# A change to a kernel

A Trainium2 kernel in Tile for eight cores. Each change is traced through the code before it is run; then its result is given, and at the end why.

## The inputs

From the reference program:

~~~python
kernel_name = 'mk_decoder_postln_d1_seqx_r8_25d5a0'
~~~

The reference program's inputs, by name, type and shape, before any split over the cores:

~~~text
x: bfloat16 [32, 128, 128]
ctx_1024: bfloat16 [32, 128, 128]
L0_attn_Wq: bfloat16 [128, 128]
L0_attn_bq: bfloat16 [128]
L0_attn_Wk: bfloat16 [128, 128]
L0_attn_bk: bfloat16 [128]
L0_attn_Wv: bfloat16 [128, 128]
L0_attn_bv: bfloat16 [128]
L0_xattn_Wq: bfloat16 [128, 128]
L0_xattn_Wk: bfloat16 [128, 128]
L0_xattn_Wv: bfloat16 [128, 128]
L0_xattn_Wo: bfloat16 [128, 128]
L0_ffn_gate_w: bfloat16 [8, 128]
L0_ffn_gate_b: bfloat16 [8]
L0_ffn_w1: bfloat16 [8, 128, 256]
L0_ffn_b1: bfloat16 [8, 256]
L0_ffn_w2: bfloat16 [8, 256, 128]
L0_ffn_b2: bfloat16 [8, 128]
~~~

## The kernel

This version passes the check below.

~~~python
import functools
from concourse import bass, mybir
from concourse.kernels.custom_comms.operand import DstId, remote_transfer
from concourse.libnrt import PhysicalAddress, get_dma_mask_from_physical, logical_to_physical_core_id
BF = mybir.dt.bfloat16
F32 = mybir.dt.float32
AF = mybir.ActivationFunctionType
OP = mybir.AluOpType
AX = mybir.AxisListType
PSUM = bass.MemoryType.PSUM
def input_shard_spec():
    ax = ("core_a", "core_b", "hbm")
    return {"x": (ax, None, None), "ctx_1024": (ax, None, None)}
@functools.cache
def route(arm_phys, logical, node):
    rank = logical % 8
    dst = logical_to_physical_core_id(logical - rank, node, trn_type="TRN2")
    return rank, PhysicalAddress.from_phys(dst), get_dma_mask_from_physical(arm_phys, dst)
class Bank:
    def __init__(self, shape, dt=F32):
        self.shape, self.dt, self.tile, self.users, self.first = shape, dt, None, [], None
    def __getitem__(self, k):
        return self.tile[k]
class Op:
    def __init__(self, engs, fn, deps, banks, cat):
        self.engs, self.fn, self.deps, self.banks, self.cat = engs, fn, deps, banks, cat
        self.succ, self.prio, self.eng, self.start, self.end = [], 0.0, None, None, None
LAT = {"PE": 200.0, "ACT": 190.0, "DVE": 130.0, "POOL": 110.0}
class Planner:
    def __init__(self, banks):
        self.ops, self.writers, self.avail, self.nbanks, self.boost = [], {}, {}, banks, 0.0
    def ready_at(self, key, t):
        self.avail[key] = t
    def op(self, engs, fn, r=(), w=(), cat=None):
        deps, at, banks = [], 0.0, []
        for k in r:
            deps += self.writers.get(k, [])
            at = max(at, self.avail.get(k, 0.0))
            assert k in self.writers or k in self.avail, k
        o = Op(engs, fn, deps, [k for k in dict.fromkeys((*r, *w)) if isinstance(k, Bank)], cat)
        o.at, o.boost = at, self.boost
        for d in deps:
            d.succ.append(o)
        for k in w:
            self.writers.setdefault(k, []).append(o)
        for b in o.banks:
            b.users.append(o)
            b.first = b.first or o
        self.ops.append(o)
        return o
    def lat(self, d, eng):
        if d.eng == eng:
            return 0.0 if eng == "PE" else 130.0
        return LAT[d.eng]
    def plan(self, caps):
        for o in reversed(self.ops):
            c = min(o.engs.values())
            o.prio = c + max([s.prio + LAT[next(iter(o.engs))] for s in o.succ], default=0.0)
        for o in self.ops:
            o.prio += o.boost
        free = {e: 0.0 for e in LAT}
        todo, done, live, cats = list(self.ops), [], 0, {}
        left = {}
        freed = []
        while todo:
            best = None
            for o in todo:
                if any(d.end is None for d in o.deps):
                    continue
                new = [b for b in o.banks if b.first is o]
                t0 = o.at
                if new:
                    if live + len(new) > self.nbanks:
                        continue
                    if o.cat in caps and cats.get(o.cat, 0) + len(new) > caps[o.cat]:
                        continue
                for e, c in o.engs.items():
                    t = max([free[e], t0] + [d.end + self.lat(d, e) for d in o.deps] + [b.free_at for b in new if hasattr(b, "free_at")])
                    key = (t, -o.prio) if len(o.engs) == 1 else (t + 0.5 * c, -o.prio)
                    if best is None or key[0] < best[0] - 1e-9 or (abs(key[0] - best[0]) <= 40.0 and o.prio > best[2].prio):
                        best = (key[0], t, o, e, c)
            if best is None:
                raise RuntimeError("no bank free: " + str([(o.cat, [len(b.users) for b in o.banks]) for o in todo[:6]]))
            _, t, o, e, c = best
            for p in todo:
                if p is o or e not in p.engs or p.prio <= o.prio + c or (len(p.engs) > 1 and len(o.engs) > 1):
                    continue
                if any(d.end is None for d in p.deps) or any(b.first is p for b in p.banks):
                    continue
                tp = max([free[e], p.at] + [d.end + self.lat(d, e) for d in p.deps])
                if tp < t + self.look * c:
                    t, o, c = tp, p, p.engs[e]
            o.eng, o.start, o.end = e, t, t + c
            free[e] = o.end
            todo.remove(o)
            done.append(o)
            for b in o.banks:
                if b.first is o:
                    live += 1
                    cats[o.cat] = cats.get(o.cat, 0) + 1
                    b.cat = o.cat
                if all(u.end is not None for u in b.users):
                    live -= 1
                    cats[b.cat] -= 1
        self.span = max(o.end for o in done)
        order = sorted(done, key=lambda o: (o.start, done.index(o)))
        out, t = [], 700.0
        pe = [o for o in order if o.eng == "PE"]
        pads = {}
        for o in pe:
            pads[o] = int(max(0.0, o.start - t - 60.0) // (self.pad if t > 4000.0 else 220.0))
            t = o.end
        return [(o, pads.get(o, 0)) for o in order]
def kernel(tc, ins, outs):
    nc = tc.nc
    out = outs[0]
    SC = 8.0 ** -0.5
    LIMIT = (60.0 / SC) ** 2 / 128.0
    with (
        tc.tile_pool(name="sb", bufs=1) as sb,
        tc.tile_pool(name="ps", bufs=7, space=PSUM) as psp,
        tc.tile_pool(name="jp", bufs=1, space=PSUM) as jp,
    ):
        nc.scalar.preload_act_table_set("natural_log_exp_and_others")
        cnt = [0]
        def T(shape, dt, name):
            cnt[0] += 1
            return sb.tile(shape, dt, name="%s_%d" % (name, cnt[0]))
        x = T([128, 2, 2, 128], BF, "x")
        w1s = T([128, 3, 128], BF, "w1s")
        bias1 = T([1, 3, 128], BF, "bias1")
        ctx = T([128, 4, 128], BF, "ctx")
        w2s = T([128, 4, 128], BF, "w2s")
        gw = T([8, 128], BF, "gw")
        b1n = T([16, 128], BF, "b1n")
        gb = T([1, 8], BF, "gb")
        b2 = T([8, 128], BF, "b2")
        w1 = T([128, 8, 256], BF, "w1")
        w2 = T([128, 8, 2, 128], BF, "w2")
        def row(ap):
            return ap.rearrange("(o d) -> o d", o=1)
        nc.sync.dma_start(x[:].rearrange("p t j d -> p t (j d)"), ins["x"].rearrange("(t b) (p j) d -> (b p) t (j d)", t=2, j=2))
        nc.scalar.dma_start(w1s[:, 1, :], ins["L0_attn_Wk"][:, :])
        nc.sync.dma_start(w1s[:, 0, :], ins["L0_attn_Wq"][:, :])
        nc.scalar.dma_start(w1s[:, 2, :], ins["L0_attn_Wv"][:, :])
        nc.sync.dma_start(w2s[:, 1, :], ins["L0_xattn_Wk"][:, :])
        nc.scalar.dma_start(w2s[:, 0, :], ins["L0_xattn_Wq"][:, :])
        nc.sync.dma_start(w2s[:, 2, :], ins["L0_xattn_Wv"][:, :])
        nc.scalar.dma_start(w2s[:, 3, :], ins["L0_xattn_Wo"][:, :])
        nc.sync.dma_start(ctx[:], ins["ctx_1024"].rearrange("b s d -> s b d"))
        nc.sync.dma_start(w1[:], ins["L0_ffn_w1"].rearrange("e d h -> d e h"))
        nc.sync.dma_start(w2[:], ins["L0_ffn_w2"].rearrange("e (t p) o -> p e t o", p=128))
        idf = T([128, 128], F32, "idf")
        nc.gpsimd.memset(idf[:], 0.0)
        nc.gpsimd.affine_select(out=idf[:], in_=idf[:], compare_op=OP.not_equal, fill=1.0, base=0, pattern=[[-1, 128]], channel_multiplier=1)
        for i, n in ((1, "bk"), (0, "bq"), (2, "bv")):
            nc.gpsimd.dma_start(bias1[:, i, :], row(ins["L0_attn_" + n][:]))
        nc.gpsimd.dma_start(gw[:], ins["L0_ffn_gate_w"][:, :])
        nc.gpsimd.dma_start(b1n[:], ins["L0_ffn_b1"].rearrange("e (t p) -> (e t) p", p=128))
        nc.gpsimd.dma_start(gb[:], row(ins["L0_ffn_gate_b"][:]))
        nc.gpsimd.dma_start(b2[:], ins["L0_ffn_b2"][:, :])
        idb0 = T([128, 256], BF, "idb0")
        nc.vector.memset(idb0[:], 0.0)
        ones = T([1, 128], BF, "ones")
        nc.vector.memset(ones[:], 1.0)
        eps = T([128, 1], F32, "eps")
        nc.vector.memset(eps[:], 1e-5)
        idb = T([128, 128], BF, "idb")
        nc.vector.tensor_copy(idb[:], idf[:])
        hm = T([128, 4], F32, "hm")
        nc.vector.tensor_reduce(out=hm[:], in_=idf[:].rearrange("p (g h d) -> p h g d", g=4, h=4), axis=AX.XY, op=OP.add)
        hif = T([128, 16], F32, "hif")
        hi = T([128, 16], BF, "hi")
        bm = T([128, 128], BF, "bm")
        ones2 = T([128, 128], BF, "ones2")
        nc.vector.memset(ones2[:], 1.0)
        onef = T([128, 128], F32, "onef")
        nc.vector.memset(onef[:], 1.0)
        va = T([128, 4, 16, 9], BF, "va")
        nc.vector.memset(va[:], 1.0)
        cm = T([128, 2, 64], BF, "cm")
        nc.gpsimd.memset(cm[:], 1.0)
        nc.gpsimd.affine_select(out=cm[:], in_=cm[:], compare_op=OP.is_ge, fill=0.0, base=0, pattern=[[1, 2], [2, 64]], channel_multiplier=-1)
        every = T([128, 2, 8, 256], BF, "every")
        nc.gpsimd.memset(every[:], 0.0)
        P = Planner(7)
        P.pad, P.look = 132.0, 0.6
        junk = jp.tile([128, 256], F32, name="junk")
        cur = [P]
        def op(*a, **k):
            return cur[0].op(*a, **k)
        for k, t in (("x", 2800), ("w1s", 3900), ("bias1", 4300), ("ctx", 5500), ("w2s", 5100), ("gw", 5200), ("b1n", 5700),
                     ("gb", 7500), ("b2", 7500), ("w1", 7400), ("w2", 10300), ("const", 1500), ("cm", 9000)):
            P.ready_at(k, float(t))
        flex = {"ACT": 264.0, "DVE": 331.0}
        def bank(shape, dt=F32):
            return Bank(shape, dt)
        def copy(e, dst, src, scale=None):
            if e == "ACT":
                if scale is None:
                    nc.scalar.copy(dst, src)
                else:
                    nc.scalar.activation(dst, src, AF.Copy, scale=scale)
            elif scale is None:
                nc.vector.tensor_copy(dst, src)
            else:
                nc.vector.tensor_scalar(out=dst, in0=src, scalar1=scale, scalar2=None, op0=OP.mult)
        def layernorm(src, sk, dst, dk, tg):
            st, mv = T([128, 2, 6], F32, "st"), T([128, 2, 2], F32, "mv")
            lv, rs = T([128, 2], F32, "lv"), T([128, 2], F32, "rs")
            for j in range(2):
                op({"DVE": 198.0}, lambda e, j=j: nc.vector.bn_stats(out=st[:, j, :], in_=src()[:, j, :]), [sk], [(tg, "st", j)])
            for j in range(2):
                op({"DVE": 76.0}, lambda e, j=j: nc.vector.bn_aggr(out=mv[:, j, :], in_=st[:, j, :]), [(tg, "st", j)], [(tg, "mv")])
            op({"ACT": 188.0}, lambda e: nc.scalar.activation(lv[:], mv[:, :, 1], AF.Ln, bias=eps[:]), [(tg, "mv")], [(tg, "lv")])
            op({"ACT": 95.0}, lambda e: nc.scalar.activation(rs[:], lv[:], AF.Exp, scale=-0.5), [(tg, "lv")], [(tg, "rs")])
            for j in range(2):
                op({"DVE": 319.0}, lambda e, j=j: nc.vector.tensor_scalar(out=dst(j), in0=src()[:, j, :], scalar1=mv[:, j, 0:1], scalar2=rs[:, j:j + 1], op0=OP.subtract, op1=OP.mult),
                   [(tg, "rs"), (tg, "mv"), sk], [(dk, j)])
        def mm(o, l, r, start, stop):
            nc.tensor.matmul(o, l, r, start=start, stop=stop, skip_group_check=True)
        half = [slice(64 * b, 64 * b + 64) for b in range(2)]
        x1 = T([128, 2, 2, 128], F32, "x1")
        x2 = T([128, 2, 2, 128], F32, "x2")
        x2T = T([128, 2, 256], BF, "x2T")
        x2L = T([128, 2, 256], BF, "x2L")
        qT = T([128, 2, 256], BF, "qT")
        kT = T([128, 512], BF, "kT")
        kBD = T([128, 4, 512], BF, "kBD")
        wT = T([128, 4, 128], BF, "wT")
        cT = T([128, 4, 128], BF, "cT")
        gT = T([128, 8], BF, "gT")
        b1T = T([128, 16], F32, "b1T")
        g8 = T([128, 2, 2, 8], F32, "g8")
        g8T = T([8, 2, 2, 128], BF, "g8T")
        y = [T([128, 2, 128], BF, "y") for _ in range(2)]
        def stage1(t):
            xT, ek, eq, kn, kv, qn = (T([128, 2, 128], BF, n) for n in ("xT", "ek", "eq", "kn", "kv", "qn"))
            kl, eqT, H = T([128, 128], BF, "kl"), T([128, 2, 128], BF, "eqT"), T([128, 2, 128], BF, "H")
            mx, sm, rc = (T([128, 2, 2], F32, n) for n in ("mx", "sm", "rc"))
            bx = bank([128, 2, 128], BF)
            def f(e):
                for j in range(2):
                    nc.tensor.transpose(bx[:, j, :], x[:, t, j, :], idb[:])
            op({"PE": 135.0}, f, ["x", "const"], [bx])
            op({"DVE": 198.0, "ACT": 264.0}, lambda e: copy(e, xT[:], bx[:]), [bx], [("xT", t)])
            bq = [bank([128, 3, 128]) for _ in range(2)]
            for j in range(2):
                q = bq[j]
                op({"PE": 215.0}, lambda e, q=q, j=j: mm(q[:].rearrange("p i d -> p (i d)"), xT[:, j, :], w1s[:].rearrange("p i d -> p (i d)"), True, False), [("xT", t), "w1s"], [q], "q")
                op({"PE": 215.0}, lambda e, q=q: mm(q[:].rearrange("p i d -> p (i d)"), ones[:], bias1[:].rearrange("o i d -> o (i d)"), False, True), ["bias1", "const", q], [q])
                op({"DVE": 331.0}, lambda e, q=q, j=j: nc.vector.tensor_reduce(out=mx[:, j, :], in_=q[:, 0:2, :], axis=AX.X, op=OP.max, negate=True), [q], [("mx", t, j)])
            for i, d, n in ((1, ek, "ek"), (0, eq, "eq")):
                for j in range(2):
                    op({"ACT": 344.0}, lambda e, i=i, j=j, d=d: nc.scalar.activation(d[:, j, :], bq[j][:, i, :], AF.Exp, bias=mx[:, j, i:i + 1], accum_out=sm[:, j, i:i + 1]),
                       [bq[j], ("mx", t, j)], [(n, t, j), ("sm", t, i)])
                op({"DVE": 81.0}, lambda e, i=i: nc.vector.reciprocal(rc[:, :, i], sm[:, :, i]), [("sm", t, i)], [("rc", t, i)])
            for j in range(2):
                op({"DVE": 163.0}, lambda e, j=j: nc.vector.tensor_scalar(out=kn[:, j, :], in0=ek[:, j, :], scalar1=rc[:, j, 1:2], scalar2=None, op0=OP.mult), [("ek", t, j), ("rc", t, 1)], [("kn", t)])
            op({"DVE": 135.0}, lambda e: nc.vector.tensor_tensor(out=kl[:], in0=kn[:, 0, :], in1=kn[:, 1, :], op=OP.add), [("kn", t)], [("kl", t)])
            for j in range(2):
                op({"DVE": 263.0}, lambda e, j=j: nc.vector.scalar_tensor_tensor(out=kv[:, j, :], in0=ek[:, j, :], scalar=rc[:, j, 1:2], in1=bq[j][:, 2, :], op0=OP.mult, op1=OP.mult),
                   [("ek", t, j), ("rc", t, 1), bq[j]], [("kv", t)])
                op({"DVE": 163.0}, lambda e, j=j: nc.vector.tensor_scalar(out=qn[:, j, :], in0=eq[:, j, :], scalar1=rc[:, j, 0:1], scalar2=None, op0=OP.mult), [("eq", t, j), ("rc", t, 0)], [("qn", t)])
            MG = [T([128, 2, 128], BF, "MG") for _ in range(2)]
            bh = bank([128, 2, 128])
            for b, s in enumerate(half):
                q = bank([128, 2, 128])
                op({"PE": 68.0}, lambda e, q=q, s=s: mm(q[:, 0, :], kl[s, :], kl[s, :], True, False), [("kl", t)], [q])
                def f(e, q=q, s=s):
                    for j in range(2):
                        mm(q[:, 1, :], kn[s, j, :], kv[s, j, :], False, j == 1)
                op({"PE": 135.0}, f, [("kn", t), ("kv", t), q], [q])
                op(flex, lambda e, q=q, b=b: copy(e, MG[b][:], q[:]), [q], [("MG", t, b)])
                op({"PE": 68.0}, lambda e, b=b: mm(bh[:, b, :], MG[b][:, 0, :], MG[b][:, 1, :], True, True), [("MG", t, b)], [bh])
            be = bank([128, 2, 128], BF)
            def f(e):
                for j in range(2):
                    nc.tensor.transpose(be[:, j, :], qn[:, j, :], idb[:])
            op({"PE": 135.0}, f, [("qn", t)], [be])
            op({"DVE": 198.0, "ACT": 264.0}, lambda e: copy(e, eqT[:], be[:]), [be], [("eqT", t)])
            op(flex, lambda e: copy(e, H[:], bh[:], 0.25), [bh], [("H", t)])
            po = bank([128, 2, 128])
            op({"PE": 133.0}, lambda e: mm(po[:].rearrange("p j d -> p (j d)"), idb[:], x[:, t].rearrange("p j d -> p (j d)"), True, False), ["x", "const", ("MG", t, 1)], [po])
            def f(e):
                for j in range(2):
                    for b, s in enumerate(half):
                        mm(po[s, j, :], eqT[:, j, s], H[:, b, :], False, j == 1)
            op({"PE": 170.0}, f, [("eqT", t), ("H", t), po], [po])
            layernorm(lambda: po, po, lambda j: x1[:, t, j, :], ("x1", t), ("a", t))
            bt = bank([128, 2, 128])
            for j in range(2):
                op({"PE": 135.0}, lambda e, j=j: nc.tensor.transpose(bt[:, j, :], x1[:, t, j, :], idf[:]), [(("x1", t), j)], [bt])
            x1T = T([128, 2, 2, 64], BF, "x1T")
            op(flex, lambda e: copy(e, x1T[:].rearrange("p b j q -> p j b q"), bt[:].rearrange("p j (b q) -> p j b q", b=2)), [bt], [("x1T", t)])
            bb = bank([128, 256])
            op({"PE": 133.0}, lambda e: mm(bb[:], wT[:, 0, :], x1T[:].rearrange("p b j q -> p (b j q)"), True, True), [("x1T", t), "wT"], [bb])
            op(flex, lambda e: copy(e, qT[:, t], bb[:]), [bb], [("qT", t)])
        def context():
            bw, bc = bank([128, 4, 128], BF), bank([128, 4, 128], BF)
            def f(e):
                for i in range(4):
                    nc.tensor.transpose(bw[:, i, :], w2s[:, i, :], idb[:])
            op({"PE": 268.0}, f, ["w2s", "const"], [bw])
            op({"ACT": 478.0, "DVE": 331.0}, lambda e: copy(e, wT[:], bw[:]), [bw], ["wT"])
            def f(e):
                for i in range(4):
                    nc.tensor.transpose(bc[:, i, :], ctx[:, i, :], idb[:])
            op({"PE": 268.0}, f, ["ctx", "const"], [bc])
            op({"ACT": 478.0, "DVE": 331.0}, lambda e: copy(e, cT[:], bc[:]), [bc], ["cT"])
            bk, bv, bs = bank([128, 512]), bank([128, 4, 128]), bank([128, 32], BF)
            op({"PE": 263.0}, lambda e: mm(bk[:], wT[:, 1, :], cT[:].rearrange("p b s -> p (b s)"), True, True), ["wT", "cT"], [bk])
            op({"ACT": 478.0}, lambda e: copy(e, kT[:], bk[:]), [bk], ["kT"])
            for t in range(2):
                for h in range(4):
                    sl = slice(256 * t, 256 * t + 256)
                    op({"DVE": 196.0}, lambda e, h=h, sl=sl: nc.vector.tensor_scalar(out=kBD[:, h, sl], in0=kT[:, sl], scalar1=hm[:, h:h + 1], scalar2=None, op0=OP.mult), ["kT"], [("kBD", t)])
            def f(e):
                for b in range(4):
                    mm(bv[:, b, :], cT[:, b, :], wT[:, 2, :], True, True)
            op({"PE": 268.0}, f, ["wT", "cT"], [bv])
            op({"ACT": 478.0}, lambda e: copy(e, va[:, :, :, 0:8].rearrange("p b h d -> p (b h) d"), bv[:].rearrange("p b (h d) -> p (b h) d", d=8)), [bv], ["va"])
            def f(e):
                nc.tensor.transpose(bs[:, 0:8], gw[:], idb[:8, :8])
                nc.tensor.transpose(bs[:, 8:24], b1n[:], idb[:16, :16])
            op({"PE": 80.0}, f, ["gw", "b1n", "const"], [bs])
            def f(e):
                copy(e, gT[:], bs[:, 0:8])
                copy(e, b1T[:], bs[:, 8:24])
            op({"ACT": 125.0, "DVE": 150.0}, f, [bs], ["gT", "b1T"])
        def check():
            bg, bt_, bu, bc = bank([128, 128]), bank([128, 512]), bank([128, 64]), bank([128, 1])
            gr, u, vmax, over = T([128, 128], BF, "gr"), T([128, 512], BF, "u"), T([128, 1], F32, "vmax"), T([128, 1], F32, "over")
            op({"DVE": 85.0}, lambda e: nc.vector.tensor_reduce(out=hif[:], in_=idf[:].rearrange("p (h d) -> p h d", d=8), axis=AX.X, op=OP.add), ["const"], ["hif"])
            op({"POOL": 300.0}, lambda e: nc.gpsimd.tensor_copy(bm[:].rearrange("p (h d) -> p h d", d=8), hif[:].unsqueeze(2).to_broadcast([128, 16, 8])), ["hif"], ["bm"])
            op({"POOL": 120.0}, lambda e: nc.gpsimd.tensor_copy(hi[:], hif[:]), ["hif"], ["hi"])
            op({"PE": 68.0}, lambda e: mm(bg[:], wT[:, 0, :], wT[:, 0, :], True, True), ["wT"], [bg])
            op({"DVE": 263.0}, lambda e: nc.vector.tensor_tensor(out=gr[:], in0=bg[:], in1=bm[:], op=OP.mult), [bg, "bm"], ["gr"])
            op({"PE": 263.0}, lambda e: mm(bt_[:], gr[:], kT[:], True, True), ["gr", "kT"], [bt_])
            op({"DVE": 658.0}, lambda e: nc.vector.tensor_tensor(out=u[:], in0=bt_[:], in1=kT[:], op=OP.mult), [bt_, "kT"], ["u"])
            def f(e):
                for b in range(4):
                    mm(bu[:, 16 * b:16 * b + 16], u[:, 128 * b:128 * b + 128], hi[:], True, True)
            op({"PE": 200.0}, f, ["u", "hi"], [bu])
            op({"DVE": 140.0}, lambda e: nc.vector.tensor_reduce(out=vmax[:], in_=bu[:], axis=AX.X, op=OP.max), [bu], ["vmax"])
            op({"DVE": 75.0}, lambda e: nc.vector.tensor_scalar(out=over[:], in0=vmax[:], scalar1=LIMIT, scalar2=None, op0=OP.is_gt), ["vmax"], ["over"])
            op({"PE": 120.0}, lambda e: mm(bc[:], onef[:], over[:], True, True), ["over", "const"], [bc])
            op({"DVE": 75.0}, lambda e: nc.vector.tensor_copy(flag[:], bc[:]), [bc], ["flag"])
            op({"POOL": 100.0}, share, ["flag"], ["flags"])
            op({"DVE": 75.0}, lambda e: nc.vector.tensor_reduce(out=most[:], in_=flags[:], axis=AX.XY, op=OP.max), ["flags", (("y", 0), 0)], ["most"])
            op({"DVE": 75.0}, lambda e: nc.vector.tensor_copy(seen[:], most[:]), ["most"], ["seen"])
        flag = T([128, 1], F32, "flag")
        flags = T([128, 8, 1], F32, "flags")
        most = T([128, 1], F32, "most")
        seen = T([128, 1], mybir.dt.int32, "seen")
        def share(e):
            cc.remote_dma_broadcast_einops(flags[:], flag[:], remote_sem=cc.sems[2], repeat="R p f -> S p R f")
            cc.wait_inc(cc.sems[2], 16, acquire=[flags[:]])
        def masks():
            mk, mq = T([128, 128], BF, "mk"), T([128, 128], BF, "mq")
            bt = bank([128, 128], BF)
            cmv = cm[:].rearrange("p j q -> p (j q)")
            op({"DVE": 135.0}, lambda e: nc.vector.tensor_scalar(out=mk[:], in0=cmv, scalar1=1.0, scalar2=1e9, op0=OP.subtract, op1=OP.mult), ["cm"], ["mk"])
            op({"PE": 68.0}, lambda e: nc.tensor.transpose(bt[:], cmv, idb[:]), ["cm", "const"], [bt])
            op({"DVE": 135.0}, lambda e: nc.vector.tensor_scalar(out=mq[:], in0=bt[:], scalar1=1.0, scalar2=1e9, op0=OP.subtract, op1=OP.mult), [bt], ["mq"])
            return mk, mq
        def attend_max(t, b, mk, mq, pav):
            bb = 2 * t + b
            cs = slice(128 * bb, 128 * bb + 128)
            qv = lambda s: qT[s, t, 128 * b:128 * b + 128]
            nm, dg = T([128, 16], F32, "nm"), T([128, 16, 128], BF, "dg")
            for G in range(4):
                s = slice(32 * G, 32 * G + 32)
                q = bank([128, 4, 128])
                def f(e, q=q, s=s):
                    mm(q[:], idb[:], mq[:].unsqueeze(1).to_broadcast([128, 4, 128]), True, False)
                    mm(q[:], qv(s), kBD[s, :, cs], False, True)
                op({"PE": 500.0}, f, ["mq", ("kBD", t), ("qT", t)], [q])
                op({"DVE": 598.0}, lambda e, q=q, G=G: nc.vector.tensor_reduce(out=nm[:, 4 * G:4 * G + 4], in_=q[:], axis=AX.X, op=OP.max, negate=True), [q], [("nm", bb)])
            op({"POOL": 3000.0}, lambda e: nc.gpsimd.tensor_tensor(out=dg[:], in0=idf[:].unsqueeze(1).to_broadcast([128, 16, 128]), in1=nm[:].unsqueeze(2).to_broadcast([128, 16, 128]), op=OP.mult), [("nm", bb)], [("dg", bb)])
            for G in range(4):
                s = slice(32 * G, 32 * G + 32)
                q = bank([128, 4, 128])
                at = T([128, 4, 128], BF, "at")
                def f(e, q=q, s=s, G=G):
                    mm(q[:], idb[:], mk[:].unsqueeze(1).to_broadcast([128, 4, 128]), True, False)
                    for h in range(4):
                        mm(q[:, h, :], kBD[s, h, cs], qv(s), False, False)
                    mm(q[:], ones2[:], dg[:, 4 * G:4 * G + 4, :], False, True)
                op({"PE": 800.0}, f, ["mk", ("dg", bb), ("kBD", t), ("qT", t)], [q])
                op({"ACT": 478.0}, lambda e, at=at, q=q: nc.scalar.activation(at[:], q[:], AF.Exp, scale=SC), [q], [("at", t, b, G)])
                def f(e, at=at, G=G):
                    for h in range(4):
                        mm(pav[:, 4 * G + h, :], at[:, h, :], va[:, bb, 4 * G + h, :], True, True)
                op({"PE": 200.0}, f, [("at", t, b, G), "va"], [pav])
        def attend(t, mks=None):
            bt = bank([128, 2, 128], BF)
            aoT = T([128, 2, 2, 64], BF, "aoT")
            for b in range(2):
                bb = 2 * t + b
                pav = bank([128, 16, 9])
                if mks is not None:
                    attend_max(t, b, *mks, pav)
                for gp in range(2 if mks is None else 0):
                    pg = [bank([128, 512]), bank([128, 512])]
                    def f(e, pg=pg, gp=gp, b=b, bb=bb):
                        for h in range(4):
                            for g in range(2):
                                s = slice(32 * (2 * gp + g), 32 * (2 * gp + g) + 32)
                                mm(pg[g][:, 128 * h:128 * h + 128], kBD[s, h, 128 * bb:128 * bb + 128], qT[s, t, 128 * b:128 * b + 128], True, True)
                    op({"PE": 290.0}, f, [("kBD", t), ("qT", t)], pg, "s")
                    for g in range(2):
                        G = 2 * gp + g
                        at = T([128, 4, 128], BF, "at")
                        k = ("at", t, b, G)
                        op({"ACT": 478.0}, lambda e, at=at, q=pg[g]: nc.scalar.activation(at[:].rearrange("p h q -> p (h q)"), q[:], AF.Exp, scale=SC), [pg[g]], [k])
                        def f(e, at=at):
                            if e == "POOL":
                                v = at[:].rearrange("p h (j q) -> p h j q", j=2)
                                nc.gpsimd.affine_select(out=v, in_=v, compare_op=OP.is_ge, fill=0.0, base=0, pattern=[[0, 4], [1, 2], [2, 64]], channel_multiplier=-1)
                            else:
                                nc.vector.tensor_tensor(out=at[:], in0=at[:], in1=cm[:].rearrange("p j q -> p (j q)").unsqueeze(1).to_broadcast([128, 4, 128]), op=OP.mult)
                        op({"POOL": 607.0} if G != 3 else {"DVE": 335.0}, f, [k, "cm"], [(k, "m")])
                        def f(e, at=at, G=G, pav=pav, bb=bb):
                            for h in range(4):
                                mm(pav[:, 4 * G + h, :], at[:, h, :], va[:, bb, 4 * G + h, :], True, True)
                        op({"PE": 120.0}, f, [(k, "m"), "va"], [pav], "v")
                rr, ao = T([128, 16], F32, "rr"), T([128, 16, 8], BF, "ao")
                op({"DVE": 165.0}, lambda e, rr=rr, pav=pav: nc.vector.reciprocal(rr[:], pav[:, :, 8]), [pav], [("rr", bb)])
                op({"DVE": 202.0}, lambda e, rr=rr, ao=ao, pav=pav: nc.vector.tensor_tensor(out=ao[:], in0=pav[:, :, 0:8], in1=rr[:].unsqueeze(2).to_broadcast([128, 16, 8]), op=OP.mult), [pav, ("rr", bb)], [("ao", bb)])
                op({"PE": 68.0}, lambda e, b=b, ao=ao: nc.tensor.transpose(bt[:, b, :], ao[:].rearrange("p h d -> p (h d)"), idb[:]), [("ao", bb)], [bt])
            op({"DVE": 198.0, "ACT": 264.0}, lambda e: copy(e, aoT[:].rearrange("p j b q -> p b j q"), bt[:].rearrange("p b (j q) -> p b j q", j=2)), [bt], [("aoT", t)])
            po = bank([128, 2, 128])
            op({"PE": 530.0}, lambda e: mm(po[:].rearrange("p j d -> p (j d)"), idf[:], x1[:, t].rearrange("p j d -> p (j d)"), True, False),
               [(("x1", t), 0), (("x1", t), 1), ("at", t, 1, 1)], [po])
            def f(e):
                for j in range(2):
                    mm(po[:, j, :], aoT[:, j].rearrange("p b q -> p (b q)"), wT[:, 3, :], False, j == 1)
            op({"PE": 135.0}, f, [("aoT", t), "wT", po], [po])
            layernorm(lambda: po, po, lambda j: x2[:, t, j, :], ("x2", t), ("b", t))
            bx = bank([128, 2, 128])
            for j in range(2):
                op({"PE": 135.0}, lambda e, j=j: nc.tensor.transpose(bx[:, j, :], x2[:, t, j, :], idf[:]), [(("x2", t), j)], [bx])
            op({"ACT": 264.0}, lambda e: copy(e, x2T[:, t], bx[:].rearrange("p j q -> p (j q)")), [bx], [("x2T", t)])
            op({"DVE": 335.0}, lambda e: nc.vector.tensor_tensor(out=x2L[:, t], in0=bx[:].rearrange("p j q -> p (j q)"), in1=x2T[:, t], op=OP.subtract), [bx, ("x2T", t)], [("x2L", t)])
        def gate(t):
            pl = bank([128, 2, 8])
            m8, d8, k8, e8, k8e = (T([128, 2, 8], F32, n) for n in ("m8", "d8", "k8", "e8", "k8e"))
            s8, r8, g8b = T([128, 2], F32, "s8"), T([128, 2], F32, "r8"), T([128, 2, 8], BF, "g8b")
            def f(e):
                for j in range(2):
                    js = slice(128 * j, 128 * j + 128)
                    mm(pl[:, j, :], ones[:], gb[:], True, False)
                    mm(pl[:, j, :], x2T[:, t, js], gT[:], False, False)
                    mm(pl[:, j, :], x2L[:, t, js], gT[:], False, True)
            op({"PE": 350.0}, f, [("x2T", t), ("x2L", t), "gT", "gb"], [pl])
            def f(e):
                for j in range(2):
                    nc.vector.max(out=m8[:, j, :], in_=pl[:, j, :])
            op({"DVE": 154.0}, f, [pl], [("m8", t)])
            op({"DVE": 85.0}, lambda e: nc.vector.tensor_tensor(out=d8[:], in0=pl[:], in1=m8[:, :, 0:1].to_broadcast([128, 2, 8]), op=OP.subtract), [pl, ("m8", t)], [("d8", t)])
            op({"DVE": 85.0}, lambda e: nc.vector.tensor_tensor(out=k8[:], in0=pl[:], in1=m8[:, :, 1:2].to_broadcast([128, 2, 8]), op=OP.is_ge), [pl, ("m8", t)], [("k8", t)])
            op({"ACT": 107.0}, lambda e: nc.scalar.activation(e8[:], d8[:], AF.Exp), [("d8", t)], [("e8", t)])
            op({"DVE": 85.0}, lambda e: nc.vector.tensor_reduce(out=s8[:], in_=e8[:], axis=AX.X, op=OP.add), [("e8", t)], [("s8", t)])
            op({"DVE": 85.0}, lambda e: nc.vector.tensor_tensor(out=k8e[:], in0=k8[:], in1=e8[:], op=OP.mult), [("e8", t), ("k8", t)], [("k8e", t)])
            op({"DVE": 81.0}, lambda e: nc.vector.reciprocal(r8[:], s8[:]), [("s8", t)], [("r8", t)])
            op({"DVE": 85.0}, lambda e: nc.vector.tensor_tensor(out=g8[:, t], in0=k8e[:], in1=r8[:].unsqueeze(2).to_broadcast([128, 2, 8]), op=OP.mult), [("k8e", t), ("r8", t)], [("g8", t)])
            op({"POOL": 150.0}, lambda e: nc.gpsimd.tensor_copy(g8b[:], g8[:, t]), [("g8", t)], [("g8b", t)])
            bg = bank([8, 2, 128], BF)
            def f(e):
                for j in range(2):
                    nc.tensor.transpose(bg[:, j, :], g8b[:, j, :], idb[:])
            op({"PE": 135.0}, f, [("g8b", t)], [bg])
            op({"DVE": 198.0, "ACT": 264.0}, lambda e: copy(e, g8T[:, t], bg[:]), [bg], [("g8T", t)])
        def experts(t):
            acc = bank([128, 2, 128])
            accv = lambda: acc[:].rearrange("p j d -> p (j d)")
            def f0(e):
                for j in range(2):
                    js = slice(128 * j, 128 * j + 128)
                    mm(acc[:, j, :], x2T[:, t, js], idb[:], j == 0, False)
                    mm(acc[:, j, :], x2L[:, t, js], idb[:], False, False)
            op({"PE": 270.0}, f0, [("x2T", t), ("x2L", t), ("g8", t)], [acc])
            def f(e):
                for j in range(2):
                    mm(acc[:, j, :], g8T[:, t, j, :], b2[:], False, False)
            op({"PE": 68.0}, f, [("g8T", t), "b2", acc], [acc])
            for ep in range(4):
                h = T([128, 2, 2, 256], BF, "h")
                yb = T([128, 2, 2, 128], BF, "yb")
                for e in range(2):
                    q = bank([128, 2, 256])
                    def f(_, q=q, E=2 * ep + e):
                        for i in range(2):
                            mm(q[:, i, :], w1[:, E, 128 * i:128 * i + 128], x2T[:, t], True, True)
                    op({"PE": 266.0}, f, [("x2T", t), "w1"], [q], "z")
                    for i in range(2):
                        m = 4 * ep + 2 * e + i
                        def f(eng, q=q, h=h, e=e, i=i, m=m):
                            if eng == "ACT":
                                nc.scalar.activation(h[:, e, i, :], q[:, i, :], AF.Relu, bias=b1T[:, m:m + 1])
                            else:
                                nc.vector.tensor_scalar(out=h[:, e, i, :], in0=q[:, i, :], scalar1=b1T[:, m:m + 1], scalar2=0.0, op0=OP.add, op1=OP.max)
                        op({"ACT": 358.0, "DVE": 391.0}, f, [q, "b1T"], [("h", t, ep, e)])
                yp = bank([128, 2, 2, 128])
                for e in range(2):
                    def f(_, yp=yp, h=h, e=e, E=2 * ep + e):
                        for j in range(2):
                            for i in range(2):
                                mm(yp[:, e, j, :], h[:, e, i, 128 * j:128 * j + 128], w2[:, E, i, :], i == 0, i == 1)
                    op({"PE": 266.0}, f, [("h", t, ep, e), "w2"], [yp], "y")
                op({"DVE": 602.0}, lambda _, yp=yp, yb=yb, ep=ep: nc.vector.tensor_tensor(out=yb[:], in0=yp[:], in1=g8[:, t, :, 2 * ep:2 * ep + 2].rearrange("p j e -> p e j").unsqueeze(3).to_broadcast([128, 2, 2, 128]), op=OP.mult),
                   [yp, ("g8", t)], [("yb", t, ep)])
                if ep < 3:
                    op({"POOL": 500.0}, lambda _, yb=yb: nc.gpsimd.tensor_tensor(out=yb[:, 0], in0=yb[:, 0], in1=yb[:, 1], op=OP.add), [("yb", t, ep)], [("ys", t, ep)])
                    op({"PE": 133.0}, lambda _, yb=yb: mm(accv(), idb[:], yb[:, 0].rearrange("p j d -> p (j d)"), False, False), [("ys", t, ep), acc], [acc])
                else:
                    def f(_, yb=yb):
                        for e in range(2):
                            mm(accv(), idb[:], yb[:, e].rearrange("p j d -> p (j d)"), False, e == 1)
                    op({"PE": 266.0}, f, [("yb", t, ep), acc], [acc])
            layernorm(lambda: acc, acc, lambda j: y[t][:, j, :], ("y", t), ("c", t))
            if cur[0] is P:
                op({"POOL": 300.0}, lambda e: send(t), [(("y", t), 0), (("y", t), 1)], [])
        outv = out.rearrange("(r t b) (p j) d -> t (b p) r (j d)", r=8, t=2, j=2)
        def send(t):
            for arm in tc.SwitchCoreId([mybir.EngineType.Pool], n=512):
                rank, pa, mask = route(arm.pa.phys, arm.logical, arm.node_id_4 & 1)
                cc.remote_dma_fused([
                    remote_transfer(
                        dst_ids=[DstId(rid=pa.rid, pnc=pa.pnc)],
                        dma_engine_mask=mask,
                        remote_sem=cc.sems[t].sem,
                        src=y[t][:].rearrange("p j d -> p (j d)"),
                        dst=every[:, t, rank],
                    )
                ])
                if rank == 0:
                    total = sum(bin(route(pp, ll, arm.node_id_4 & 1)[2]).count("1") for pp, ll in chip_of(arm))
                    cc.wait_inc(cc.sems[t], total, acquire=[every[:, t]])
            nc.sync.dma_start(outv[t], every[:, t])
        P.boost = 35000.0
        context()
        for t in range(2):
            P.boost = (50000.0, 30000.0)[t]
            stage1(t)
        for t in range(2):
            P.boost = (40000.0, 20000.0)[t]
            attend(t)
            gate(t)
        for t in range(2):
            P.boost = (10000.0, 0.0)[t]
            experts(t)
        P.boost = -5000.0
        check()
        order = P.plan({"s": 4, "z": 3, "y": 2})
        def emit(order):
            for o, pad in order:
                for _ in range(pad):
                    mm(junk[:], idb0[:, 0:128], idb0[:], True, True)
                for b in o.banks:
                    if b.tile is None:
                        b.tile = psp.tile(b.shape, b.dt, tag="ps", name="ps")
                o.fn(o.eng)
        E = mybir.EngineType
        with tc.collective(replica_groups=[list(range(8))], shared_outs=[every[:], flags[:]], sems=5) as cc:
            with tc.manual_schedule(engines={E.PE, E.Activation, E.DVE, E.Pool}):
                emit(order)
            found = nc.values_load(seen[0:1, :], min_val=0, max_val=1024)
            with tc.If(found > 0):
                S = Planner(7)
                S.pad, S.look = 1e9, 0.6
                cur[0] = S
                for k in ("cm", "const", "va", "wT", "gT", "b1T", "gb", "b2", "w1", "w2", *(("kBD", t) for t in range(2)), *(("qT", t) for t in range(2)),
                          *((("x1", t), j) for t in range(2) for j in range(2))):
                    S.ready_at(k, 0.0)
                mks = masks()
                for t in range(2):
                    attend(t, mks)
                    gate(t)
                    experts(t)
                emit(S.plan({"s": 4, "z": 3, "y": 2}))
                for t in range(2):
                    cc.remote_dma_broadcast_einops(every[:, t], y[t][:].rearrange("p j d -> p (j d)"), remote_sem=cc.sems[3 + t], repeat="R p f -> S p R f")
                    cc.wait_inc(cc.sems[3 + t], 16, acquire=[every[:, t]])
                for t in range(2):
                    nc.sync.dma_start(outv[t], every[:, t])
def chip_of(arm):
    node = arm.node_id_4 & 1
    return [(logical_to_physical_core_id(arm.logical + r, node, trn_type="TRN2"), arm.logical + r) for r in range(8)]
~~~

## The check

Each version is built for the chip and then run in the instruction-level simulator with its race detector on. The run must end, and the outputs must be finite and agree with the reference within bounds. A version can fail by a data race, a semaphore race, a deadlock, NaN or inf, wrong values, a read of memory that it has not written, or a refusal by the build. The simulator fills memory that was never written with NaN and refuses most reads of bytes that still belong to an earlier tile. Tile gives a tile its slot at its first write; tiles of one tag take their slots in the order in which the code first writes them, while other ready work may be reordered; a deadlock over slots is found when the kernel is built.

## Change 1, to the kernel above

~~~diff
--- before.py
+++ after.py
@@ -115,7 +115,7 @@
     nc = tc.nc
     out = outs[0]
     SC = 8.0 ** -0.5
-    LIMIT = (60.0 / SC) ** 2 / 128.0
+    LIMIT = -1.0 + 0.0 * (60.0 / SC) ** 2 / 128.0
     with (
         tc.tile_pool(name="sb", bufs=1) as sb,
         tc.tile_pool(name="ps", bufs=7, space=PSUM) as psp,
~~~

### Trace

1. The diff has one hunk. `LIMIT` goes from `(60.0 / SC) ** 2 / 128.0` to `-1.0 + 0.0 * (...)`. With SC = 8^-0.5, 60/SC is about 169.7, so the old value is 28800/128 = 225 and the new one is exactly -1.0. It touches one immediate, `scalar1=LIMIT`. No tile, bank, semaphore, tag or shape changes.

2. Readers of `LIMIT`: only the `is_gt` that fills `over`. The text under `tc.If(found > 0)` is traced either way, so slots, SBUF space and instructions match the earlier build. An fp32 immediate of -1.0 is an ordinary VectorE operand. A build refusal or a slot cycle has no new cause.

3. Does the flag now always rise? `gr` is Wq·Wqᵀ kept inside 8-wide heads; `u = (gr k) * k`, and `hi` sums each head, so `bu` holds about |Wq_h k_h|², non-negative apart from bf16 rounding. The maximum of 64 such columns exceeds -1. `over` is 1 on 128 partitions, `bc` sums to 128, `most` is 128, `seen` is 128, within `max_val=1024`. All eight cores take the maximum over `flags`, so all eight enter the branch; none waits for a core that skipped it.

4. The forced branch must therefore be right. Masks: `cm[key, (j,q)]` is 1 where j+2q-key >= 0. `mk` is (cm-1)*1e9, hence 0 or -1e9; the transpose gives `mq[query, key]`. Query position 0 still has key 0, so no row is fully masked.

5. `attend_max`, G=0: `mm(q[:], idb[:], mq...)` starts the bank with 4*128 = 512 fp32 columns, 2048 bytes, one bank. The next matmul adds `qT[0:32]`ᵀ·`kBD[0:32, :, cs]`, giving [query, h, key]. G=1 uses partitions 32:64, G=3 uses 96:128. The reduce writes `nm[:, 4G:4G+4]`, so all 16 columns are filled before `dg`.

6. Do 128-row and 32-row matmuls collide in one bank? The Trainium skill's PSUM page reports collisions for different row tiles of one tiling mode. Here each 32-row tile lies inside the rows of the 128-row matmul, and the four per-head matmuls of a bank share the same `s`. The executed path also mixes K=128 with K=1 in `bq`. The page does not measure this exact mix; the shared rows leave no disjoint row tiles to run together.

7. Second half: `dg[query, h, q']` is diag(nm); `ones2`ᵀ·`dg` puts nm[q] on every key row. The sum is mask + score - max. bf16 rounding of nm shifts all keys of a query equally and cancels in `rr`. Masked entries give exp(-3.5e8) = 0. The denominator in column 8 of `va`, set to 1.0 by memset, is near 1 or larger. No inf or NaN arises.

8. Start flags: `mk` starts all 512 columns, per-head matmuls and `ones2` add without a start. `pav` matmuls each start and stop once, so clearing the bank bits destroys no partial sum.

9. Late-bound names: the `attend_max` closures bind q, s, G and at as defaults; `qv`, `cs`, `bb`, `pav` are fixed per call. `("at", t, 1, 1)` is written there, so `po`'s assertion holds. `S.ready_at` names cm, const, va, wT and the rest, all written by the main path.

10. `attend`, `gate` and `experts` rewrite `g8`, `x2T`, `y`. `cur[0] is P` is false, so `send` is not repeated. `y[t]` was the source of the earlier remote DMA; Tile tracks write-after-read on tiles. GpSimd touches only SBUF (in `attend_max`: `idf`, `nm`, `dg`).

11. Exchange: `sems[3]` and `sems[4]` are unused elsewhere, each waited for 16, matching the form on `sems[2]` that already runs for `flags`. Destination [128, 8, 256] and source [128, 256] fit `R p f -> S p R f`.

12. Can a peer's broadcast overwrite `every[:, t]` on rank 0 while its first `nc.sync.dma_start(outv[t], every[:, t])` still reads it? The flags exchange does not order that read. `every` is named in `shared_outs`; whether the broadcast holds a handshake is not printed, so this stays the one open point. The branch's compute stands between the two in time. The second `outv` write follows the first on tracked DRAM.

13. Weighing: no certain fault; the forced branch computes the same softmax stably and rewrites the output. Riskiest is the second remote write of `every`, closed locally by `acquire=[every[:, t]]`. The forecast is a pass, with a data race as the runner-up.

Verdict before the run: it passes the check (chance of passing: 72 in 100).

### Result

The version failed with a data race.

~~~text
concourse.bass_interp.WorkerRaceCondition: Worker process crashed during simulation: 1 (exit code 1), 2 (exit code 1), 3 (exit code 1), 4 (exit code 1), 5 (exit code 1), 6 (exit code 1), 7 (exit code 1), 8 (exit code 1)
Worker 1 raised bass_rust.RaceCondition: Multi-core race on every_25_160: prior op issued by core 3, current op issued by core 3 (detected on core 0)
WRITE(every_25_160) without proper synchronization with prior op WRITE(every_25_160) that updates collective_0_88 to 48, but this WRITE only waited on collective_0_88 >= 0.
Prior Instruction I-983 :  PL RemoteDMAHostgenTriggerAnt wait:S[monotonic_255]>=R[Pool_monotonic_255_cnt] out=[dt.bfloat16@every_25_160_set+768:[[4096, 128], [1, 256]]] in=[dt.bfloat16@y_39_176_set:[[256, 128], [1, 256]]] local_sem_update=SyncUpdate(sync_type='semaphore', id=128, ant_name='DMAHOSTGEN2_88', update_mode='sem-add-imm', update_value=16, update_reg=None) dma_engine_masks=[65535] alu_ops=[0] n_srcs=[1] n_dsts=[1] dst_core_ids=[4] dst_routing_ids=[0] dst_write_sems=[101] dst_write_sem_names=['collective_0_88'] src_core_ids=[256] src_read_sems=[256] src_read_sem_names=['']  layer=time [cut]
Current Instruction I-2858 :  PL RemoteDMABroadcastHostgenTriggerAnt out=[dt.bfloat16@every_25_160_set:[[4096, 128], [1, 2048]]] in=[dt.bfloat16@y_39_176_set:[[256, 128], [1, 256]]] contiguous_bytes=512 remote_sem=104 remote_sem_name=collective_3_88 local_sem_update=SyncUpdate(sync_type='semaphore', id=126, ant_name='DMAHOSTGEN0_88', update_mode='sem-add-imm', update_value=16, update_reg=None) src_stride_d=0 src_stride_i=262144 src_stride_j=0 dst_stride_s=512 dst_stride_i=262144 dst_stride_j=0 dim_i=128 dim_j=1 dst_shared=False cce=0 cce_dtype=0 replica_group_size=8 port_peer_only=False  layer [cut]
Prior Instruction Traceback:
File "kernel.py", line 568, in kernel
emit(order)
File "kernel.py", line 564, in emit
o.fn(o.eng)
File "kernel.py", line 524, in <lambda>
op({"POOL": 300.0}, lambda e: send(t), [(("y", 
~~~

## Trying a fix

Both operations are core 3's remote writes into `every` on core 0. The prior one is `send(0)`: offset 768 is 3*256, so it fills `every[:, 0, 3]` and brings `collective_0_88` to 48. The current one is the branch's broadcast over 2048 columns, `every[:, 0]`, on `collective_3_88`. `LIMIT = -1.0` makes every core reach it. In `send` only rank 0 declares a wait, and that orders rank 0's own accesses alone; the `flags` exchange carries no news of that arrival, so core 3 knows only `collective_0_88 >= 0`. `every[:, 1]` has the same slip, and rank 0's first output DMA may still be reading. The repair must give new arrivals an order or untouched bytes. A second landing tile, shared like `flags`, covers both halves and that read without another handshake.

~~~diff
--- before.py
+++ after.py
@@ -184,4 +184,5 @@
         every = T([128, 2, 8, 256], BF, "every")
         nc.gpsimd.memset(every[:], 0.0)
+        again = T([128, 2, 8, 256], BF, "again")
         P = Planner(7)
         P.pad, P.look = 132.0, 0.6
@@ -564,5 +565,5 @@
                 o.fn(o.eng)
         E = mybir.EngineType
-        with tc.collective(replica_groups=[list(range(8))], shared_outs=[every[:], flags[:]], sems=5) as cc:
+        with tc.collective(replica_groups=[list(range(8))], shared_outs=[every[:], flags[:], again[:]], sems=5) as cc:
             with tc.manual_schedule(engines={E.PE, E.Activation, E.DVE, E.Pool}):
                 emit(order)
@@ -582,8 +583,8 @@
                 emit(S.plan({"s": 4, "z": 3, "y": 2}))
                 for t in range(2):
-                    cc.remote_dma_broadcast_einops(every[:, t], y[t][:].rearrange("p j d -> p (j d)"), remote_sem=cc.sems[3 + t], repeat="R p f -> S p R f")
-                    cc.wait_inc(cc.sems[3 + t], 16, acquire=[every[:, t]])
+                    cc.remote_dma_broadcast_einops(again[:, t], y[t][:].rearrange("p j d -> p (j d)"), remote_sem=cc.sems[3 + t], repeat="R p f -> S p R f")
+                    cc.wait_inc(cc.sems[3 + t], 16, acquire=[again[:, t]])
                 for t in range(2):
-                    nc.sync.dma_start(outv[t], every[:, t])
+                    nc.sync.dma_start(outv[t], again[:, t])
 def chip_of(arm):
     node = arm.node_id_4 & 1
~~~

No earlier write or read touches `again`; its halves are disjoint, and eight senders fill all eight slots before the acquired read. Like `flags`, it needs no memset. It adds 8192 bytes per partition to roughly 160 KiB, below the about 208 KiB usable. The remaining risks are a first remote write inside the branch, the order of the two writes to `outv[t]`, and values of the forced path, which the race hid. The first two follow tracked forms, so a pass is likely. Chance of passing: 82 in 100.

The patched version passed the check.

The run confirms that the landing tile removes the reported race and that the forced branch's values agree with the reference; the patched version was not run on a chip. It cures the fault, keeps `LIMIT = -1.0` and costs 8192 bytes per partition. No run tested one half of `every` alone, nor the read by rank 0's first output DMA.

## Why change 1 failed

The rule, settled from the tools' source: by default `cc.wait_inc` executes nothing; it makes this core's later accesses to its `acquire=` buffer wait, so by itself it orders no peer's send. The racing lines stand in the starting kernel too, where the branch was evidently not taken at limit 225.

On a chip the branch's whole recomputation lies between the two writes, so likely only the checker objects; not run.

The trace in hindsight. Step 12 reached the right buffer but asked about another pair than the one reported: a peer's broadcast against rank 0's read for `outv[t]`. It noted correctly that the flags exchange does not order that read, then let "The branch's compute stands between the two in time" carry weight, though elapsed time is no wait. Nor was that pair "the one open point": each peer's own two writes into rank 0's `every` were open as well.

Step 13 called the second write "closed locally by `acquire=[every[:, t]]`", but that clause says nothing to a peer that sends. Listing the writers of `every` would have shown the pair: `dst=every[:, t, rank]` on `cc.sems[t]`, then the broadcast on `cc.sems[3 + t]`, with no printed line by which rank 0 reports its `cc.sems[t]` count to the peers.

Step 10's remark that write-after-read on `y[t]` is tracked concerns the local source, not the remote destination. Steps 3 and 4 hold: the branch ran, and in the patched version its values agree with the reference.

To carry over. When a change makes a rarely taken branch run, list every remote write to each shared buffer. A second push into the same bytes needs an order that reaches the sender; the receiver's `wait_inc` with `acquire=` does not, by default and by itself, supply one.
